# A change to a kernel

A Trainium2 kernel in raw Bass. Each change is traced through the code before it is run; then its result is given, and at the end why.

## The inputs

The reference program's inputs, by name, type and shape:

~~~text
x: float32 [6250, 128]
src: int32 [106250]
dst: int32 [106250]
edge_weight: float32 [106250]
L0_gnn_W1l: float32 [128, 128]
L0_gnn_b1l: float32 [128]
L0_gnn_W1r: float32 [128, 128]
L0_gnn_W2l: float32 [128, 128]
L0_gnn_b2l: float32 [128]
L0_gnn_W2r: float32 [128, 128]
L1_gnn_W_conv: float32 [128, 64]
L1_gnn_b_conv: float32 [64]
L1_gnn_W_lin: float32 [64, 128]
L1_gnn_b_lin: float32 [128]
L2_gnn_W1: float32 [128, 128]
L2_gnn_b1: float32 [128]
L2_gnn_W2: float32 [128, 128]
L2_gnn_b2: float32 [128]
L3_gnn_batch_ptr: int32 [11]
L3_gnn_W: float32 [3, 4, 128, 128]
L3_gnn_bias: float32 [3, 128]
L3_gnn_gamma: float32 [3, 128]
L3_gnn_beta: float32 [3, 128]
~~~

## The kernel

This version passes the check below. Parts that the changes do not touch are left out, as marked.

~~~python
import concourse.bass as bass
from concourse import mybir
from contextlib import ExitStack
import itertools
F32 = mybir.dt.float32
I32 = mybir.dt.int32
BF16 = mybir.dt.bfloat16
ALU = mybir.AluOpType
ACT = mybir.ActivationFunctionType
P = 128
N, D, E = 6250, 128, 106250
D1 = 64
TILES = -(-N // P)
LAST = N - (TILES - 1) * P
CHUNKS = 832
# ... lines 16 to 21 left out
RING = 64
SUB = 8
BATCH = 4
BODY = 16
GT = 7
# ... lines 27 to 29 left out
HOPS = 3
LAYERS = 3
LINKS = 16
STAGES = 5
assert RING >= AHEAD + 32 and RING >= NQ + TILES - 1 and STEPS % BODY == 0
assert CHUNKS % RING == 0 and TILES % GT == 0
CHP = 36
STP = CHP
# ... lines 38 to 51 stand in the diff
NEAR = 40
# ... lines 53 to 60 stand in the diff
        self.sparse, self.dense, self.lead, self.trail = sparse, dense, lead, trail
        self.ns = sum(sparse)
        assert self.ns + sum(dense) == TILES and not any(w % 2 for w in sparse)
        self.starts = [sum(dense[:k]) for k in range(len(dense) + 1)]
        self.pairs = self.ns // 2
        self.batches = self.pairs * STP // HB
        self.mm = sum(dense) * TILES
        self.beats = self.mm // 11
        order = [(-(-sum(dense[:k + 1]) * TILES * self.beats // self.mm) - 1, 0, self.ns + self.starts[k], w, k)
                 for k, w in enumerate(dense)]
        order += [(self.beat_of(sum(sparse[:q + 1]) // 2 * STP // HB - 1), 1, sum(sparse[:q]), w, q)
                  for q, w in enumerate(sparse)]
        self.order = sorted(order)
        self.ng = len(order)
        self.rank = {(o[1], o[4]): r for r, o in enumerate(self.order)}
        self.turns = [self.order[0][0] + 1]
# ... lines 77 to 82 stand in the diff
        k = sum(self.starts[i] * TILES <= m for i in range(1, len(self.dense)))
        return k, m - self.starts[k] * TILES
    def beat_of(self, batch):
# ... lines 86 to 93 stand in the diff
            q += 1
        return q
# ... lines 96 to 102 stand in the diff
NC = len(CUTS) - 1
AHEAD_OF_ROWS = 90
class Lanes:
    def __init__(self, chunk0, chunk1, lo, hi):
        self.edge0, self.lane, self.lo, self.hi = chunk0 * P, chunk1 - chunk0, lo, hi
        self.width = NEAR + self.lane + NEAR + 1
# ... lines 109 to 115 stand in the diff
GROUP0 = [sum(p.ng for p in SPLITS[:a]) for a in range(STG + 1)]
BATCH0 = [sum(p.batches for p in SPLITS[:a]) for a in range(STG + 1)]
PAIR0 = [sum(p.pairs for p in SPLITS[:a]) for a in range(STG + 1)]
BEAT0 = [sum(p.beats for p in SPLITS[:a]) for a in range(STG + 1)]
UNIT0 = [sum(len(SPLITS[i].dense) * FROM[i].ng for i in range(a)) for a in range(STG + 1)]
DENSE = [(a, k) for a in range(STG) for k in range(len(SPLITS[a].dense))]
SPARSE = [(a, q) for a in range(STG) for q in range(len(SPLITS[a].sparse))]
DENSE_AT = {g: i for i, g in enumerate(DENSE)}
SPARSE_AT = {g: i for i, g in enumerate(SPARSE)}
MOST = max(p.pairs for p in SPLITS)
NS = TILES - 1
RBLOCKS = -(-((TILES + 1) // 2) // RB)
WBLOCKS = -(-MOST // RB)
WINDOW = 40
PAIRS = (TILES + 1) // 2
EDGES = E + 66 * P
# ... lines 132 to 138 stand in the diff
    m = p.beat_of(c // HB) * p.mm // p.beats
    k, m = p.place_of(min(m, p.mm - 1))
    ends = itertools.accumulate(o[3] * p.dense[k] for o in FROM[a].order)
    return k * FROM[a].ng + sum(e <= m for e in ends) - AHEAD_UNITS
def turning(beat):
    return [(a, r) for a in range(STG) if 0 <= beat - BEAT0[a] < 2 * SPLITS[a].beats
            for r in range(SPLITS[a].ng) if BEAT0[a] + SPLITS[a].turns[r] == beat]
def unit_turn(a, k, u):
    return UNIT0[a] + k * FROM[a].ng + u
def ln_turn(a, r):
    return sum(SPLITS[i].ng for i in (1, 2, 4, 7, 10) if i < a) + (r * 2 if a == STG - 1 else r)
def xo_turn(a, r):
    return sum(SPLITS[i].ng for i in (0, 1, 2, 3, 4, 7, 10) if i < a) + r
def turns_back(kind):
    return kind not in (3, 4, "hop3")
def turn_no(a, r):
    return sum(SPLITS[i].ng for i in range(a) if turns_back(KINDS[i])) + r
ROWS = ["L0_gnn_b1l", "L0_gnn_b2l", "L1_gnn_b_lin", "L2_gnn_b1", "L2_gnn_b2"]
SQUARE = ["L0_gnn_W1l", "L0_gnn_W1r", "L0_gnn_W2l", "L0_gnn_W2r"]
def program(nc, A, out):
    ctx = ExitStack()
    with ctx:
# ... lines 161 to 164 left out
        def sem(name):
            return ctx.enter_context(nc.semaphore(name))
# ... lines 167 to 183 left out
        dinv = sb("dinv", [P, 2, TILES])
        dtmp = sb("dtmp", [P, 2, TILES])
        dmask = sb("dmask", [P, 2, TILES])
        ring_f = sb("ring_f", [P, CHP, D])
# ... lines 188 to 202 left out
        f_wgt = sb("f_wgt", [P, MOST * CHP])
        f_dst = sb("f_dst", [P, TILES, SPAN])
        f_win = sb("f_win", [P, MOST, CHP])
# ... lines 206 to 220 left out
        d2sq = sb("d2sq", [P, TILES])
# ... lines 222 to 227 left out
        high_parts = [x[:, :, :].rearrange("p t d -> p (t d)").bitcast(BF16).rearrange("p (t k d) -> p t k d", k=2, d=D)
                      for x in (hcur, acc)]
        ring = rflat[:, 0:RING * D].rearrange("p (r d) -> p r d", d=D)
        tb = rflat[:, RING * D:RING * D + GT * D].rearrange("p (t d) -> p t d", d=D)
# ... lines 232 to 238 stand in the diff
        zin = zz[:, 0:2 * GT, :]
        zT = zz[:, 2 * GT:4 * GT, :]
        zflat = zz[:, :, :].rearrange("p t d -> p (t d)")
        z4 = zz[:, 0:4, :]
        zT4 = [zz[:, 4:8, :], zz[:, 8:12, :]]
        hT4 = [zz[:, 12:16, :], zz[:, 16:20, :]]
# ... lines 245 to 250 left out
        wc = sb("wc", [P, D1])
        twice = sb("twice", [P, D1])
        wlin = sb("wlin", [D1, D])
        bc = sb("bc", [D1, 1])
# ... lines 255 to 263 left out
        iota = sb("iota", [P, P])
# ... lines 265 to 286 left out
        after = [3584 + 7 * sum(p.width for p in LISTS[:i]) for i in range(NC + 1)]
# ... lines 288 to 304 left out
        pwide = pb("pwide", [P, 3072])
# ... lines 306 to 309 left out
        t_bank = [pwide[:, 1024 + i * 512:1536 + i * 512] for i in range(2)]
        o_bank = [pwide[:, 2048 + i * 512:2560 + i * 512] for i in range(2)]
        def names(text):
            return [sem(n) for n in text.split()]
# ... lines 314 to 316 left out
        landed = [sem(f"landed{q}") for q in range(NQ)]
# ... lines 318 to 322 left out
        v_group = sem("v_group")
# ... lines 324 to 326 left out
        zeroed_counts, zeroed_weights = ([sem(f"zeroed_{m}{i}") for i in range(ZQ)] for m in ("counts", "weights"))
        back = sem("back")
        norm_rdy, norm_ps, norm_turned, narrow_ps = names("norm_rdy norm_ps norm_turned narrow_ps")
        acc_final = sem("acc_final")
        v_same, e_out, lanes_free, w_nat = names("v_same e_out lanes_free w_nat")
# ... lines 332 to 342 stand in the diff
        ACC0 = BATCH
        STEP0 = RING
        table_v = table.rearrange("(t p) d -> p t d", p=P)
        out_v = out[0:(TILES - 1) * P, :].rearrange("(t p) d -> p t d", p=P)
        class Way:
            steps = STEPS
            chunks = CHUNKS
# ... lines 350 to 385 left out
        def x_of(a):
            return hcur if a % 2 == 0 else acc
# ... lines 388 to 395 left out
        def tiles_v(a):
            return tables[a % 2].rearrange("(t p) d -> p t d", p=P)
# ... lines 398 to 405 left out
        def uses_h(kind):
            return kind in (0, 1, "hop1")
        block = ctx.enter_context(nc.Block())
        @block.sync
        def _(sp):
# ... lines 411 to 417 left out
            def lane_load(to, a, p):
                whole_ = min((E - p.edge0) // p.lane, P)
                rest, n, at = E - p.edge0 - whole_ * p.lane, NEAR + 1, NEAR + p.lane
                rows_ = a[p.edge0:p.edge0 + whole_ * p.lane].rearrange("(p t) -> p t", t=p.lane)
                sp.dma_start(to[0:whole_, NEAR:at], rows_).then_inc(lanes_in, 16)
                ahead = min(whole_ + 1, P)
                rows_ahead = a[p.edge0 - p.lane:p.edge0 + (ahead - 1) * p.lane].rearrange("(p t) -> p t", t=p.lane)
                sp.dma_start(to[0:ahead, 0:NEAR], rows_ahead[:, p.lane - NEAR:p.lane]).then_inc(lanes_in, 16)
                if whole_ == P:
                    rows_ = a[p.edge0 + p.lane:p.edge0 + (P + 1) * p.lane].rearrange("(p t) -> p t", t=p.lane)
                    sp.dma_start(to[:, at:at + n], rows_[:, 0:n]).then_inc(lanes_in, 16)
                    return
                sp.dma_start(to[0:whole_ - 1, at:at + n], rows_[1:whole_, 0:n]).then_inc(lanes_in, 16)
                last = a[E - rest:E].rearrange("(p t) -> p t", p=1)
                sp.dma_start(to[whole_ - 1:whole_, at:at + min(rest, n)], last[:, 0:min(rest, n)]).then_inc(lanes_in, 16)
                sp.dma_start(to[whole_:whole_ + 1, NEAR:NEAR + rest], last).then_inc(lanes_in, 16)
# ... lines 434 to 443 left out
            for to, a, tail in ((e_dst, d, pad_i), (e_src, s, zflat.bitcast(I32)), (e_wgt, w, zflat)):
                sp.dma_start(to[0:E].rearrange("(p e) -> p e", p=50), a.rearrange("(p e) -> p e", p=50)).then_inc(e_out, 16)
                sp.dma_start(to[E:EDGES].rearrange("(p e) -> p e", p=P), tail[:, 0:66]).then_inc(e_out, 16)
            sp.dma_start(xres[:, 0:TILES - 1, :],
                         A["x"][0:(TILES - 1) * P, :].rearrange("(t p) d -> p t d", p=P)).then_inc(in_x, 16)
            sp.dma_start(xres[0:LAST, TILES - 1, :], A["x"][(TILES - 1) * P:N, :]).then_inc(in_x, 16)
            def load_h():
                sp.dma_start(hcur[:, 0:TILES - 1, :],
                             A["x"][0:(TILES - 1) * P, :].rearrange("(t p) d -> p t d", p=P)).then_inc(in_h, 16)
                sp.dma_start(hcur[0:LAST, TILES - 1, :], A["x"][(TILES - 1) * P:N, :]).then_inc(in_h, 16)
            def fast():
                wait_zeroed(sp, zeroed_counts, ZQ, EARLY.zeros_short)
# ... lines 456 to 462 left out
                for a in range(STG):
                    m = weights if a >= STAGES else counts
                    if a == STAGES:
                        sp.wait_ge(scattered[NC], LISTS[NC].lane * 16)
                    for k, w in enumerate(SPLITS[a].dense):
                        if a == 0 and k in CUTS:
                            sp.wait_ge(scattered[CUTS.index(k)], LISTS[CUTS.index(k)].lane * 16)
                        of = m[k * P:(k + 1) * P, :].rearrange("p (b n) -> p b n", n=512)
                        for u in range(FROM[a].ng):
                            n = unit_turn(a, k, u)
                            first, nb = FROM[a].order[u][2], FROM[a].order[u][3]
                            if a == STAGES and n < UNIT0[a] + SLOTS:
                                sp.wait_ge(unit_used, UNIT0[a])
                                sp.wait_ge(batch_done, BATCH0[a])
                            elif n >= SLOTS:
                                sp.wait_ge(unit_used, n - SLOTS + 1)
                            if a == STG - 1 and k == 0 and u == SLOTS:
                                sp.dma_start(x_of(a + 1)[:, :, :], x_kept).then_inc(f_back, 16)
                            to = (room_short if a < STAGES else room)[:, n % SLOTS, 0:nb * w * P].rearrange("p (b n) -> p b n", b=nb)
                            sp.dma_start(to, of[:, first:first + nb, 0:w * P]).then_inc(unit_in[n % SLOTS], 16)
                sp.wait_ge(f_out, (LATE.ng + (LATE.dense[-1] > 1)) * 16)
            def whole(way):
# ... lines 485 to 522 left out
                sp.dma_start(out[(TILES - 1) * P:N, :], acc[0:LAST, TILES - 1, :]).then_inc(out_done, 16)
# ... lines 524 to 526 left out
        def _(pool):
            pool.iota(iota_i[:, :], pattern=[[1, P]], base=0, channel_multiplier=0).then_inc(g_const, 1)
            pool.iota(ci[:, :], pattern=[[P, CG]], base=0, channel_multiplier=1).then_inc(g_const, 1)
            pool.iota(step_i, pattern=[[1, STEPS]], base=0, channel_multiplier=0).then_inc(g_const, 1)
# ... lines 531 to 535 left out
            for c in range(CHP):
                pool.memset(lows[:, :, c:c + 1], float(LOWS[c])).then_inc(g_lows, 1)
            def scatter(which, i):
                m = (weights if which == NC else counts).rearrange("s (n a) -> (s n) a", a=1)
                pool.indirect_dma_start(
                    out=m, out_offset=bass.IndirectOffsetOnAxis(ap=lane_idx[which][:, i:i + 1], axis=0),
                    in_=lane_val[which][:, i:i + 1], in_offset=None).then_inc(scattered[which], 16)
# ... lines 543 to 556 left out
            def fast():
                for i in range(AHEAD_OF_ROWS, LISTS[0].lane):
                    scatter(0, i)
                for which in range(1, NC):
                    pool.wait_ge(lanes_ready, which + 1)
                    wait_zeroed(pool, zeroed_counts, ZQ, 4 * CUTS[which + 1])
                    for i in range(LISTS[which].lane):
                        scatter(which, i)
                pool.wait_ge(lanes_ready, NC + 1)
                assert sum(QUOTA) == LISTS[NC].lane
                for a, p in enumerate(SPLITS):
                    rows_from = A["x"] if a == 0 else tables[a % 2]
                    if a:
                        pool.wait_ge(rows_out, GROUP0[a] * 16)
                    if a == 0:
# ... lines 572 to 581 stand in the diff
                                                in_offset=bass.IndirectOffsetOnAxis(ap=f_src[:, c:c + 1], axis=0)
                                                ).then_inc(chunk_in[slot], 16)
                        while a < STAGES and put * p.pairs * CHP < (c + 1) * (QUOTA[a] - WINDOW):
                            scatter(NC, sum(QUOTA[:a]) + put)
                            put += 1
                    while a < STAGES and put < QUOTA[a]:
                        scatter(NC, sum(QUOTA[:a]) + put)
# ... lines 589 to 623 left out
        def _(act):
# ... lines 625 to 628 left out
            act.dma_start(bc[:, :], A["L1_gnn_b_conv"].rearrange("(n a) -> n a", a=1)).then_inc(in_w, 16)
# ... lines 630 to 632 left out
            for i, n in enumerate(ROWS):
                act.dma_start(rows[:, i, :], A[n].partition_broadcast(P)).then_inc(in_w, 16)
            for i, n in enumerate(("bias", "gamma", "beta")):
# ... lines 636 to 638 left out
            zero_short(act, EARLY, counts, zeroed_counts, ZQ)
            def root_degrees():
                act.wait_ge(v_steps, 2)
                act.activation(dtmp[:, :, :], dtmp[:, :, :], ACT.Sqrt).then_inc(a_deg, 1)
            def fast():
# ... lines 644 to 652 stand in the diff
                bank = pstep[SPARSE_AT[a, k] % 2] if sparse_ else dense_bank[DENSE_AT[a, k] % 2]
                if sparse_:
                    act.wait_ge(batch_done, BATCH0[a] + sum(p.sparse[:k + 1]) // 2 * STP // HB)
                else:
                    act.wait_ge(unit_used, unit_turn(a, k + 1, 0))
                zT = zT4[G % 2][:, 0:w, :].rearrange("p t d -> p (t d)")
                if G >= 2:
                    act.wait_ge(lin_done, G - 1)
# ... lines 661 to 703 stand in the diff
                if a == STG - 1:
                    act.wait_ge(f_var, ln_turn(a, r) + 2)
                    act.activation(sd[:, 0:w], sd[:, 0:w], ACT.Sqrt).then_inc(f_sd, 1)
                    act.wait_ge(fin_rdy, r + 1)
                    if first + w == TILES:
                        act.dma_start(out[(TILES - 1) * P:N, :], x_to[0:LAST, TILES - 1, :]).then_inc(f_out, 16)
# ... lines 710 to 717 stand in the diff
                    act.activation(zT, t_bank[0][:, 0:w * P], ACT.Copy).then_inc(norm_turned, 1)
                act.wait_ge(xo_rdy, xo_turn(a, r) + 1)
                if kind in (0, 1, 2, 3):
                    act.dma_start(tiles_v(a + 1)[:, cols, :], t4[G % 2][:, 0:w, :]).then_inc(rows_out, 16)
                    return
                for j in range(w):
                    ins = act.activation(x_to[:, first + j, :], xres[:, first + j, :], ACT.Copy,
                                         scale=dinv[:, 1, first + j:first + j + 1])
                ins.then_inc(x_rdy, 1)
                if kind == 4:
                    act.dma_start(x_kept[:, cols, :], xres[:, cols, :]).then_inc(f_kept, 16)
                act.wait_ge(x_rdy, G + 1)
                act.dma_start(tiles_v(a + 1)[:, cols, :], x_to[:, cols, :]).then_inc(rows_out, 16)
# ... lines 731 to 735 left out
            def dense(way, a, kind, layer):
                if kind == 0:
                    act.wait_ge(v_tabs, 1)
                    wait_zeroed(act, zeroed_counts, ZQ, EARLY.zeros_short)
                def quarter(a, it, q):
                    act.wait_ge(pe_step, way.step(a) + it * RING + ((q + 1) * NQ - RING))
                    act.sem_inc(act_go, 1)
                    act.activation(stage[:, q * NQ:(q + 1) * NQ], src_idx[:, bass.ds(it * RING + q * NQ, NQ)],
                                   ACT.Copy).then_inc(idx_staged, 1)
# ... lines 745 to 756 left out
                scale = scale_of(kind)
                def scaled(g):
                    for j in range(GT):
                        ins = act.activation(zin[:, j, :], acc[:, bass.ds(g * GT + j, 1), :], ACT.Copy,
                                             scale=scale[:, bass.ds(g * GT + j, 1)])
# ... lines 762 to 765 left out
                def transposed(g):
                    act.wait_ge(zt_ps, a * GROUPS + g + 1)
                    act.sem_inc(act_go, 1)
                    for lo in range(0, n, 4):
                        hi = min(lo + 4, n)
                        last = act.activation(zT[:, lo:hi, :].rearrange("p t n -> p (t n)"),
                                              pT[:, lo * P:hi * P], ACT.Copy)
                    last.then_inc(zt_ready, 1)
                def hidden(g):
                    if kind == 2:
                        act.wait_ge(h64_ps, g + 1)
                        act.sem_inc(act_go, 1)
                        for lo, hi in ((0, 4), (4, 7)):
                            last = act.activation(zT[0:D1, GT + lo:GT + hi, :].rearrange("p t n -> p (t n)"),
                                                  pT[0:D1, lo * P:hi * P], ACT.Relu, bias=bc[:, :])
                        last.then_inc(h64_ready, 1)
                def norm(g):
                    first = {1: 0, 2: 1, 4: 2}.get(kind)
# ... lines 784 to 809 left out
        def _(pe):
# ... lines 811 to 820 left out
            for i in range(4):
                last = pe.transpose(pstep[0][:, i * P:(i + 1) * P], wraw[:, i, :], ident[:, :])
            last.then_inc(p_tabs, 1)
            slots = [pe.alloc_register(f"pe_slot{j}") for j in range(BODY)]
            def tables_and_degrees():
                pe.wait_ge(fast_rows, 2 * RBLOCKS * 16)
                pe.wait_ge(v_walk, 1)
                for k in range(RBLOCKS):
# ... lines 829 to 831 left out
                    last = pe.transpose(pwide[:, 1536 + at:1536 + at + n], rows_w[0:n, k, :], ident[0:n, 0:n])
                    if k * RB < MOST:
                        at = 1024 + (k + 1) * RB * CHP
                        last = pe.transpose(pwide[:, at:at + n], rows_sf[0:n, k, :], ident[0:n, 0:n])
# ... lines 836 to 842 left out
            def general():
# ... lines 844 to 848 left out
                for s in range(CG):
                    n = min(P, STEPS - s * P)
                    for k in range(CG):
                        last = pe.matmul(pT[0:n, 1024 + s:1025 + s], ge[:, k, s * P:s * P + n], ones[:, 0:1],
# ... lines 853 to 855 left out
                for k in range(CG):
                    last = pe.transpose(pO[:, k * P:(k + 1) * P], snat[:, k, :], ident[:, :])
                last.then_inc(p_tabs, 1)
                pe.wait_ge(v_walk, 2)
                for k in range(CG):
                    last = pe.transpose(pT[:, k * P:(k + 1) * P], dstep[:, k, :], ident[:, :])
                last.then_inc(p_tabs, 1)
                for k in range(CG):
                    last = pe.transpose(pT[:, 1024 + k * P:1024 + (k + 1) * P], wstep[:, k, :], ident[:, :])
# ... lines 865 to 878 left out
            def step(way, a, it, j, gathers):
                if j % BATCH == 0:
                    pe.wait_ge(hot_ready, way.built(a) + it * (BODY // BATCH) + (j // BATCH + 1))
                    pe.wait_ge(acc_done, way.added(a) + it * BODY + (j - (BATCH - 1)))
# ... lines 883 to 885 left out
                slot = pe.snap(slots[j], min_val=0, max_val=RING - 1)
                pe.matmul(pstep[j // BATCH % 2][:, j % BATCH * D:(j % BATCH + 1) * D], hot[:, j, :],
                          ring[:, bass.ds(slot, 1), :], start=True, stop=True).then_inc(pe_step, 1)
# ... lines 889 to 912 left out
            def batches(beat):
# ... lines 914 to 947 left out
            def sweep(a, p, m):
# ... lines 949 to 955 left out
                first, nb, n = FROM[a].order[u][2], FROM[a].order[u][3], unit_turn(a, k, u)
                bank = dense_bank[at % 2]
                begins, ends = done == 0, done == w * (TILES - 1)
                if begins and at >= 2:
                    b, kb = DENSE[at - 2]
                    pe.wait_ge(z_done, GROUP0[b] + SPLITS[b].rank[0, kb] + 1)
                if o == 0 and j == 0:
                    if k == 0 and a:
                        pe.wait_ge(x_rdy, GROUP0[a - 1] + u + 1)
                    pe.wait_ge(unit_in[n % SLOTS], (n // SLOTS + 1) * 16)
                own = KINDS[a] in (2, 3, 4)
# ... lines 967 to 979 left out
                if o == nb - 1:
                    ins.then_inc(unit_used, 1)
            def selves(a, bank, first, w, shared=False):
                for i in range(w):
                    parts = parts_of(a)
                    for k, part in enumerate(parts):
                        ins = pe.matmul(bank[:, i * P:(i + 1) * P], part[:, first + i, :], ident_short[:, :], start=False,
                                        stop=i == w - 1 and k == len(parts) - 1, skip_group_check=shared)
                return ins
            def edges(a, p, batch, n):
                pair, i = divmod(batch * HB + n, STP)
                q = p.group(pair)
                first, w, at = sum(p.sparse[:q]), p.sparse[q], SPARSE_AT[a, q]
                low = (2 * pair - first) * P + LOWS[i]
                bank = pstep[at % 2]
# ... lines 995 to 1007 stand in the diff
                    ins.then_inc(batch_done, 1)
            def turned(a, r):
                G, first, w = GROUP0[a] + r, SPLITS[a].order[r][2], SPLITS[a].order[r][3]
                pe.wait_ge(z_done, G + 1)
                if uses_h(KINDS[a]) and (r or KINDS[a] == 1):
                    pe.wait_ge(po_done, G)
                for j in range(w):
                    z = zT4[G % 2][:, j, :]
                    if KINDS[a] == 2:
                        ins = pe.matmul(t_bank[0][:, j * D1:(j + 1) * D1], z, twice[:, :], start=True, stop=True)
                    elif KINDS[a] not in (0, 1):
                        ins = pe.transpose(t_bank[0][:, j * P:(j + 1) * P], z, ident[:, :])
                if uses_h(KINDS[a]):
# ... lines 1021 to 1027 left out
                ins.then_inc(f_zt_ps, 1)
            def hidden(a, r):
                w = SPLITS[a].order[r][3]
                pe.wait_ge(f_zt_done, turn_no(a, r) + 1)
                for j in range(w):
                    ins = pe.transpose(t_bank[1][0:D1, j * P:(j + 1) * P], z4[:, j, 0:D1], ident[:, :])
                ins.then_inc(f_h_ps, 1)
            def mixed(a, r):
                G, w, kind = GROUP0[a] + r, SPLITS[a].order[r][3], KINDS[a]
                layer = (a - STAGES) // HOPS
                pe.wait_ge(z_done, G + 1)
                if uses_h(kind):
                    pe.wait_ge(f_zt_done, turn_no(a, r) + 1)
                if kind == 2:
                    pe.wait_ge(f_h_done, r + 1)
# ... lines 1043 to 1060 left out
            def dense(way, a, kind, layer):
# ... lines 1062 to 1064 left out
                with pe.Fori(0, GROUPS) as g:
                    pe.wait_ge(z_ready, a * GROUPS + g + 1)
                    pe.sem_inc(pe_go, 1)
                    for j in range(n):
                        last = pe.transpose(pT[:, j * P:(j + 1) * P], zin[:, j, :], ident[:, :])
                    last.then_inc(zt_ps, 1)
# ... lines 1071 to 1073 left out
                    if kind == 2:
                        zf = zT[:, 0:GT, :].rearrange("p t n -> p (t n)")
                        for lo, hi in ((0, 512), (512, GT * P)):
                            last = pe.matmul(pT[0:D1, lo:hi], wc[:, :], zf[:, lo:hi], start=True, stop=True)
                        last.then_inc(h64_ps, 1)
                        pe.wait_ge(h64_ready, g + 1)
                        pe.sem_inc(pe_go, 1)
                    for j in range(GT):
                        o = pO[:, j * P:(j + 1) * P]
                        z, h = zT[:, j, :], zT[:, GT + j, :]
                        if kind in (0, 1):
                            last = pe.matmul(o, z, w0[:, 2 * kind, :], start=True, stop=False)
                            last = pe.matmul(o, h, w0[:, 2 * kind + 1, :], start=False, stop=True)
                        elif kind == 2:
                            last = pe.matmul(o, zT[0:D1, GT + j, :], wlin[:, :], start=True, stop=True)
                        elif kind in (3, 4):
                            last = pe.matmul(o, z, w2[:, kind - 3, :], start=True, stop=True)
                        else:
# ... lines 1092 to 1094 left out
                            last = pe.matmul(o, z, w3[:, bass.ds(layer * (HOPS + 1) + k, 1), :],
                                             start=(k != 1), stop=True)
                    last.then_inc(o_ps, 1)
# ... lines 1098 to 1102 left out
        def _(dve):
            V = nc.vector
            count = [0]
            def link(ins):
                count[0] += 1
                ins.then_inc(v_chain, 1)
                dve.wait_ge(v_chain, count[0])
# ... lines 1110 to 1128 left out
            def summed(which):
                p, val = LISTS[which], lane_val[which][:, :]
                dst, eq, src, key, mask, lost = lanes[which][0:6]
                mid = slice(NEAR, NEAR + p.lane)
# ... lines 1133 to 1135 left out
                if which < NC:
# ... lines 1137 to 1141 left out
                    V.reduce_sum(same[:, which:which + 1], eq[:, mid], axis=mybir.AxisListType.X).then_inc(v_same, 1)
                    dve.wait_ge(v_same, which + 1)
# ... lines 1144 to 1149 left out
                for k in range(1, NEAR + 1):
# ... lines 1151 to 1157 left out
                    link(V.tensor_tensor(lost[:, mid], lost[:, mid], eq[:, NEAR - k:NEAR - k + p.lane], ALU.add))
            def place(which):
                p, val = LISTS[which], lane_val[which][:, :]
                l_dst, l_dst2, l_src, l_f0, l_f1, l_i5, l_i6 = (v[:, NEAR:NEAR + p.lane] for v in lanes[which][0:7])
                l_si, l_hi, l_di, l_lo = (v.bitcast(I32) for v in (l_dst, l_src, l_i5, l_i6))
                link(V.tensor_scalar(l_f0, l_dst, float(p.hi), None, ALU.is_lt))
                link(V.tensor_scalar(l_f1, l_dst, float(p.lo), None, ALU.is_ge))
                link(V.tensor_tensor(l_f0, l_f0, l_f1, ALU.mult))
                link(V.tensor_scalar(l_i5, l_i5, 0.5, None, ALU.is_lt))
                link(V.tensor_tensor(l_f0, l_f0, l_i5, ALU.mult))
                link(V.tensor_tensor(val, val, l_f0, ALU.mult))
                link(V.tensor_single_scalar(l_lo, step_i[:, 0:p.lane], 255, ALU.bitwise_and))
                link(V.tensor_copy(l_f1, l_lo))
# ... lines 1171 to 1178 stand in the diff
                link(V.tensor_tensor(l_dst, l_dst, l_f1, ALU.add))
                link(V.tensor_scalar(l_src, l_src, spare[:, 0:1], None, ALU.subtract))
                link(V.tensor_tensor(l_src, l_src, l_f0, ALU.mult))
                link(V.tensor_scalar(l_src, l_src, spare[:, 0:1], None, ALU.add))
                link(V.tensor_copy(l_di, l_dst))
# ... lines 1184 to 1189 left out
                link(V.tensor_copy(l_dst2, l_hi))
# ... lines 1191 to 1234 left out
            lo, mid, hi = begun[0:1, 0:2 * full:2], begun[0:1, 1:2 * full:2], begun[0:1, 2:2 * full + 1:2]
# ... lines 1236 to 1311 left out
            def tables():
                dve.wait_ge(fast_rows, 2 * RBLOCKS * 16)
                last = MIX + 3
# ... lines 1315 to 1336 left out
            def degree_walk():
# ... lines 1338 to 1341 left out
                nodes = iota[:, :].rearrange("p (a d) -> p a d", a=1).broadcast_to([P, SPAN, P])
# ... lines 1343 to 1353 left out
            def general():
# ... lines 1355 to 1370 left out
                for k in range(CG):
                    last = V.tensor_scalar(ge[:, k, :], step_f, cf[:, k:k + 1], None, ALU.is_ge)
                last.then_inc(p_walk, 1)
# ... lines 1374 to 1391 left out
                for k in range(CG):
                    last = V.tensor_scalar(dstep[:, k, :], dstep[:, k, :], base_col[:, k:k + 1], None, ALU.subtract)
                last.then_inc(v_walk, 1)
# ... lines 1395 to 1417 left out
            def walk(stepped, added, lo, hi, weighted, to_all, width):
                with dve.Fori(lo, hi) as it:
                    for q in range(0, BODY, 4):
                        dve.load(tiles[q % 8:q % 8 + 4], tile_row[0:1, bass.ds(it * BODY + q, 4)])
                        for j in range(q, q + BATCH):
# ... lines 1423 to 1426 left out
                            if j == q:
                                dve.wait_ge(pe_step, stepped + it * BODY + (j + BATCH))
                            dve.wait_ge(acc_done, added + it * BODY + (j + 1))
                            dve.sem_inc(dve_go, 1)
                            to = to_all[:, bass.ds(tile, 1), :]
# ... lines 1432 to 1434 left out
                dve.wait_ge(acc_done, added + (hi * BODY + 1))
# ... lines 1436 to 1454 left out
            def then(ins):
                fast_count[0] += 1
                ins.then_inc(f_chain, 1)
                dve.wait_ge(f_chain, fast_count[0])
# ... lines 1459 to 1464 left out
            def fast():
                tables()
                dve.wait_ge(in_x, 32)
                for at in range(0, TILES, 7):
                    ins = split_up(lambda k: part_of(0, k)[:, at:at + 7, :], xres[:, at:at + 7, :], first_rest)
                    then(ins)
# ... lines 1471 to 1473 left out
                link(V.tensor_tensor(d2sq[:, :], dinv[:, 1, :], dinv[:, 1, :], ALU.mult))
                dve.sem_inc(fast_go, 1)
                V.memset(lanes[NC][1].bitcast(I32), PAD_DST)
                V.memset(lanes[NC][4].bitcast(I32), 0)
                V.memset(lanes[NC][6], 0.0).then_inc(lanes_free, 1)
                dve.wait_ge(lanes_in, 16 * (LOADS + MORE_LOADS))
# ... lines 1480 to 1507 stand in the diff
                layer = (a - STAGES) // HOPS
                sl = slice(first, first + w)
                xo, tt = xres[:, sl, :], t4[G % 2][:, 0:w, :]
                po = o_bank[G % 2][:, 0:w * P].rearrange("p (t d) -> p t d", d=D)
                if G >= 2:
                    dve.wait_ge(x_rdy, min(G - 1, GROUP0[STG - 1]))
                if kind in (1, 2, 4, "hop2"):
                    row = rows3[:, 0, layer:layer + 1, :] if kind == "hop2" else rows[:, kind:kind + 1, :]
                    then(V.tensor_tensor(xo, xo, row.broadcast_to([P, w, D]), ALU.add))
                if 1 <= G <= GROUP0[STAGES - 1] + 1:
                    dve.wait_ge(rows_out, min(G, GROUP0[STAGES - 1]) * 16)
# ... lines 1519 to 1539 left out
                if kind == "hop1" and layer == 0:
                    dve.wait_ge(f_kept, SPLITS[STAGES - 1].ng * 16)
# ... lines 1542 to 1558 left out
                turn = ln_turn(a, r)
# ... lines 1560 to 1606 left out
            def passed_on_short(a, r, tt, ins):
                first, w = SPLITS[a].order[r][2], SPLITS[a].order[r][3]
                ins.then_inc(xo_rdy, 1)
                dve.wait_ge(xo_rdy, xo_turn(a, r) + 1)
                if a == 1:
                    split_up(lambda k: narrow_part(k)[:, first:first + w, :], tt[:, :, 0:D1]).then_inc(x_rdy, 1)
                else:
                    split_up(lambda k: part_of(a + 1, k)[:, first:first + w, :], tt).then_inc(x_rdy, 1)
                dve.wait_ge(x_rdy, GROUP0[a] + r + 1)
            def spread_of(tt, w, turn):
# ... lines 1617 to 1623 left out
                dve.wait_ge(f_sd, turn + 1)
# ... lines 1625 to 1630 left out
            def dense(way, a, kind, layer):
# ... lines 1632 to 1639 left out
                if kind in (1, 2, 4, "hop2"):
                    row = rows3[:, 0, bass.ds(layer, 1), :] if kind == "hop2" else rows[:, kind:kind + 1, :]
# ... lines 1642 to 1656 left out
                def finished(g):
                    G = a * GROUPS + g
# ... lines 1659 to 1683 left out
                        chained(V.tensor_tensor(t[:, :, :], po, (outacc if kind == "hop3" else xres)[:, sl, :], ALU.add))
# ... lines 1685 to 1749 left out
            def final():
                total = STAGES + LAYERS * HOPS
                for g in range(GROUPS):
                    G = g + total * GROUPS
# ... lines 1754 to 1782 left out
~~~

## The check

Each version is built for the chip and then run in the instruction-level simulator with its race detector on. The run must end, and the outputs must be finite and agree with the reference within bounds. A version can fail by a data race, a semaphore race, a deadlock, NaN or inf, wrong values, a read of memory that it has not written, or a refusal by the build. The simulator fills memory that was never written with NaN and refuses most reads of bytes that still belong to an earlier tile.

## Change 1, to the kernel above

~~~diff
--- before.py
+++ after.py
@@ -38,14 +38,15 @@
 MIX = 16
 BIAS = 16
 RB = 3
-HOTS = 27
+RS = 24
+PB = 4
 HB = 3
 WIN = 64
 LOWS = [min(max((15 * c - 56) >> 1, 0), 2 * P - WIN) for c in range(CHP)]
 LEAD, TRAIL = 6, 8
 GAP = 4
 FAR = 8
-QUOTA = [32, 154, 72, 142, 132]
+QUOTA = [34, 164, 77, 152, 140]
 SLOTS = 6
 UNIT = 4
 ZQ = 2
@@ -53,8 +54,8 @@
 WIDE = 680
 WALK = 15
 STG = 14
-FH = 5
-assert STP % HB == 0 and HOTS % HB == 0 and 2 * MIX + 4 == CHP
+SOON = 3
+assert STP % HB == 0 and RS % HB == 0 and 2 * MIX + 4 == CHP
 KINDS = [0, 1, 2, 3, 4] + ["hop1", "hop2", "hop3"] * LAYERS
 class Split:
     def __init__(self, sparse, dense, lead=LEAD, trail=TRAIL, gap=GAP, last=GAP):
@@ -77,6 +78,8 @@
         for o in self.order[1:-1]:
             self.turns.append(max(o[0] + 1, self.turns[-1] + gap))
         self.turns.append(max(self.order[-1][0] + 1, self.turns[-1] + last))
+        self.ends = [o[0] for o in self.order]
+        self.ends_turned = [max(e, t + 1) for e, t in zip(self.ends, [-1] + self.turns)]
         self.zeros = 7 * (len(dense) - 1) + -(-TILES // (28 if dense[-1] == 1 else 7))
         self.zeros_short = 4 * len(dense)
     def place_of(self, m):
@@ -86,8 +89,10 @@
         return self.lead + batch * (self.beats - self.lead - self.trail) // self.batches
     def batches_by(self, beat):
         return sum(self.beat_of(i) <= beat for i in range(self.batches))
-    def moved_on(self, r):
-        return min(self.batches_by(self.turns[r] + 1), self.batches) + FH
+    def batches_at(self, beat):
+        return [i for i in range(self.batches) if self.beat_of(i) == beat]
+    def groups_at(self, beats, beat):
+        return [r for r in range(self.ng) if beats[r] == beat]
     def group(self, pair):
         q = 0
         while sum(self.sparse[:q + 1]) <= 2 * pair:
@@ -96,7 +101,7 @@
 PARTS = 3
 FIRST = Split([4, 4], [4] * 9 + [3, 2], 108, -6)
 EARLY = Split([4, 4], [4] * 9 + [3, 2], 12, 8)
-LATE = Split([4, 4, 4, 4, 2], [4] * 7 + [3], 9, -2, last=2)
+LATE = Split([4, 4, 4, 4], [4] * 7 + [3, 2], 9, -2, last=2)
 SECOND = Split([4, 4], [4] * 9 + [3, 2], 12, 8, FAR, FAR)
 SPLITS = [FIRST, SECOND] + [EARLY] * 3 + [LATE] * 9
 CUTS = [0, 3, 7, len(EARLY.dense)]
@@ -109,7 +114,7 @@
         assert NEAR < self.lane <= self.edge0
 LISTS = [Lanes(chunk0, chunk1, (EARLY.ns + 4 * CUTS[i]) * P, min((EARLY.ns + 4 * CUTS[i + 1]) * P, N))
          for i, (chunk0, chunk1) in enumerate(((132, 347), (334, 619), (607, CHUNKS)))]
-LISTS.append(Lanes(300, CHUNKS, LATE.ns * P, N))
+LISTS.append(Lanes(265, CHUNKS, LATE.ns * P, N))
 LOADS = 6 * (NC - 1) + 10 + 2 * NC
 MORE_LOADS = 15
 FROM = [SPLITS[max(a - 1, 0)] for a in range(STG)]
@@ -132,7 +137,8 @@
 BOUNDS = [(max(0, 17 * P * n - 1500) // (P * P), min((17 * P * n + 1500) // (P * P), CG - 1)) for n in range(1, TILES)]
 SPAN = CHP - WALK
 WB = SPAN // HB
-assert SPAN % HB == 0 and HOTS * WIN <= (SPAN - 7) * P and SPAN >= MIX + 3 and SPAN >= BODY
+assert SPAN % HB == 0 and PB * HB * (WIN + P) <= 2 * (SPAN - 7) * P and SPAN >= MIX + 3 and SPAN >= BODY
+assert RS + PB * HB <= CHP
 AHEAD_UNITS = 6
 def pace(a, c):
     p = SPLITS[a]
@@ -232,7 +238,11 @@
         t = rflat[:, (RING + GT) * D:(RING + 2 * GT) * D].rearrange("p (t d) -> p t d", d=D)
         stage = sb("stage", [P, RING], I32)
         hot = sb("hot", [P, SPAN, P])
-        windows = hot[:, :, :].rearrange("p s (h d) -> p (s h) d", d=WIN)
+        shorts = hot[:, :, :].rearrange("p s d -> p (s d)").bitcast(BF16)
+        windows = shorts[:, 0:PB * HB * WIN].rearrange("p (s d) -> p s d", d=WIN)
+        row_low = shorts[:, PB * HB * WIN:PB * HB * (WIN + P)].rearrange("p (s d) -> p s d", d=P)
+        row_high, row_mid = (ring_f[:, RS + i * PB * HB // 2:RS + (i + 1) * PB * HB // 2, :].rearrange(
+            "p s d -> p (s d)").bitcast(BF16).rearrange("p (s d) -> p s d", d=P) for i in range(2))
         rest_of = hot[:, SPAN - 7:SPAN, :]
         first_rest = rflat[:, small + TILES * D // 2:small + TILES * D // 2 + 7 * D].rearrange("p (t d) -> p t d", d=D)
         zz = sb("zz", [P, 4 * GT, D])
@@ -332,11 +342,11 @@
         scattered = [sem(f"scattered{i}") for i in range(NC + 1)]
         v_begun, off_ready, fast_rows, p_fast, v_x, in_h, fast_go, parts_rdy = names(
             "v_begun off_ready fast_rows p_fast v_x in_h fast_go parts_rdy")
-        chunk_in = [sem(f"chunk_in{c}") for c in range(CHP)]
+        chunk_in = [sem(f"chunk_in{c}") for c in range(RS)]
         unit_in = [sem(f"unit_in{i}") for i in range(SLOTS)]
-        (unit_used, hot_built, batch_done, x_rdy, rows_out, z_done, f_zt_ps, f_zt_done, f_h_ps, f_h_done,
+        (unit_used, row_high_in, row_parts_in, batch_done, x_rdy, rows_out, z_done, f_zt_ps, f_zt_done, f_h_ps, f_h_done,
          lin_done, po_done, f_var, f_sd, xo_rdy, fin_rdy, f_chain, f_kept, f_back, f_out) = names(
-            "unit_used hot_built batch_done x_rdy rows_out z_done f_zt_ps f_zt_done f_h_ps f_h_done "
+            "unit_used row_high_in row_parts_in batch_done x_rdy rows_out z_done f_zt_ps f_zt_done f_h_ps f_h_done "
             "lin_done po_done f_var f_sd xo_rdy fin_rdy f_chain f_kept f_back f_out")
         pool_go, pe_go, act_go, dve_go, sp_go = names("pool_go pe_go act_go dve_go sp_go")
         DEG = STEPS
@@ -572,10 +582,9 @@
                         wait_zeroed(pool, zeroed_weights, 1, LATE.zeros)
                     put = 0
                     for c in range(p.pairs * CHP):
-                        pair, slot = divmod(c, CHP)
-                        if PAIR0[a] + pair > 0:
-                            freed = (PAIR0[a] + pair - 1) * STP + slot
-                            pool.wait_ge(batch_done, freed // HB + 1)
+                        turn, slot = divmod(PAIR0[a] * CHP + c, RS)
+                        if turn:
+                            pool.wait_ge(row_parts_in, ((turn - 1) * RS + slot) // HB + 1)
                         if a and c % 2 == 0 and pace(a, c) > 0:
                             pool.wait_ge(unit_used, UNIT0[a] + pace(a, c))
                         pool.indirect_dma_start(out=ring_f[:, slot, :], out_offset=None, in_=rows_from[:, :],
@@ -644,9 +653,36 @@
                 root_degrees()
                 act.wait_ge(fast_go, 1)
                 wait_zeroed(act, zeroed_weights, 1, LATE.zeros)
-                for a in range(STG):
-                    for r in range(SPLITS[a].ng):
-                        post(a, r)
+                for a, p in enumerate(SPLITS):
+                    for b in range(-SOON, p.turns[-1] + 2):
+                        for batch in p.batches_at(b + SOON):
+                            high_rows(a, batch)
+                        if not turns_back(KINDS[a]):
+                            for r in p.groups_at(p.ends, b):
+                                sums_out(a, r)
+                        if turns_back(KINDS[a]):
+                            for r in p.groups_at(p.turns, b):
+                                turned_out(a, r)
+                        for r in p.groups_at(p.turns, b - 1):
+                            if KINDS[a] == 2:
+                                hidden_out(a, r)
+                            moved_out(a, r)
+                        if turns_back(KINDS[a]):
+                            for r in p.groups_at(p.ends_turned, b):
+                                sums_out(a, r)
+            def high_rows(a, batch):
+                n = BATCH0[a] + batch
+                (turn, slot), at = divmod(n * HB, RS), n % PB * HB
+                if n >= PB:
+                    act.wait_ge(batch_done, n - PB + 1)
+                for i in range(HB):
+                    act.wait_ge(chunk_in[slot + i], (turn + 1) * 16)
+                    if a >= STAGES:
+                        ins = act.activation(row_high[:, at + i, :], ring_f[:, slot + i, :], ACT.Copy,
+                                             scale=f_wgt[:, batch * HB + i:batch * HB + i + 1])
+                if a < STAGES:
+                    ins = act.activation(row_high[:, at:at + HB, :], ring_f[:, slot:slot + HB, :], ACT.Copy)
+                ins.then_inc(row_high_in, 1)
             def sums_out(a, r):
                 G, p = GROUP0[a] + r, SPLITS[a]
                 _, sparse_, first, w, k = p.order[r]
@@ -661,43 +697,43 @@
                 if a <= 2 and G - GROUP0[1] >= 2:
                     act.wait_ge(narrow_ps, min(G - GROUP0[1] - 1, SECOND.ng))
                 act.activation(zT, bank[:, 0:w * P], ACT.Copy).then_inc(z_done, 1)
-            def soon(a, r):
-                p = SPLITS[a]
-                return KINDS[a] in (4, "hop3") and 0 < r < p.ng and p.order[r][0] <= p.turns[r - 1] + 1
-            def post(a, r):
+            def turned_out(a, r):
                 kind, G, p = KINDS[a], GROUP0[a] + r, SPLITS[a]
-                _, sparse_, first, w, k = p.order[r]
+                first, w = p.order[r][2], p.order[r][3]
+                cols = slice(first, first + w)
+                x_to = x_of(a + 1)
+                hT = hT4[G % 2][:, 0:w, :].rearrange("p t d -> p (t d)")
+                act.wait_ge(f_zt_ps, turn_no(a, r) + 1)
+                if kind == 2:
+                    for j in range(w):
+                        ins = act.activation(z4[:, j, 0:D1], t_bank[0][:, j * D1:(j + 1) * D1], ACT.Copy,
+                                             scale=dinv[:, 0, first + j:first + j + 1])
+                    ins.then_inc(f_zt_done, 1)
+                if kind in ("hop1", "hop2"):
+                    for j in range(w):
+                        ins = act.activation(x_to[:, first + j, :], t_bank[0][:, j * P:(j + 1) * P], ACT.Copy,
+                                             scale=d2sq[:, first + j:first + j + 1])
+                    ins.then_inc(x_rdy, 1)
+                if uses_h(kind):
+                    act.activation(hT, t_bank[1][:, 0:w * P], ACT.Copy).then_inc(f_zt_done, 1)
+                elif kind != 2:
+                    act.sem_inc(f_zt_done, 1)
+                if kind in ("hop1", "hop2"):
+                    act.wait_ge(x_rdy, G + 1)
+                    act.dma_start(tiles_v(a + 1)[:, cols, :], x_to[:, cols, :]).then_inc(rows_out, 16)
+            def hidden_out(a, r):
+                w = SPLITS[a].order[r][3]
+                act.wait_ge(f_h_ps, r + 1)
+                act.activation(hT4[(GROUP0[a] + r) % 2][0:D1, 0:w, :].rearrange("p t d -> p (t d)"),
+                               t_bank[1][0:D1, 0:w * P], ACT.Relu, bias=bc[:, :]).then_inc(f_h_done, 1)
+            def moved_out(a, r):
+                kind, G, p = KINDS[a], GROUP0[a] + r, SPLITS[a]
+                first, w = p.order[r][2], p.order[r][3]
                 cols = slice(first, first + w)
                 x_to = x_of(a + 1)
                 zT = zT4[G % 2][:, 0:w, :].rearrange("p t d -> p (t d)")
-                hT = hT4[G % 2][:, 0:w, :].rearrange("p t d -> p (t d)")
-                if not soon(a, r):
-                    sums_out(a, r)
-                if turns_back(kind):
-                    act.wait_ge(f_zt_ps, turn_no(a, r) + 1)
-                    if kind == 2:
-                        for j in range(w):
-                            ins = act.activation(z4[:, j, 0:D1], t_bank[0][:, j * D1:(j + 1) * D1], ACT.Copy,
-                                                 scale=dinv[:, 0, first + j:first + j + 1])
-                        ins.then_inc(f_zt_done, 1)
-                    if kind in ("hop1", "hop2"):
-                        for j in range(w):
-                            ins = act.activation(x_to[:, first + j, :], t_bank[0][:, j * P:(j + 1) * P], ACT.Copy,
-                                                 scale=d2sq[:, first + j:first + j + 1])
-                        ins.then_inc(x_rdy, 1)
-                    if uses_h(kind):
-                        act.activation(hT, t_bank[1][:, 0:w * P], ACT.Copy).then_inc(f_zt_done, 1)
-                    elif kind != 2:
-                        act.sem_inc(f_zt_done, 1)
-                    if kind in ("hop1", "hop2"):
-                        act.wait_ge(x_rdy, G + 1)
-                        act.dma_start(tiles_v(a + 1)[:, cols, :], x_to[:, cols, :]).then_inc(rows_out, 16)
-                if kind == 2:
-                    act.wait_ge(f_h_ps, r + 1)
-                    act.activation(hT4[G % 2][0:D1, 0:w, :].rearrange("p t d -> p (t d)"), t_bank[1][0:D1, 0:w * P],
-                                   ACT.Relu, bias=bc[:, :]).then_inc(f_h_done, 1)
-                if soon(a, r + 1):
-                    sums_out(a, r + 1)
+                if kind in ("hop1", "hop2"):
+                    return
                 if kind in (1, 2, 4, "hop3"):
                     act.wait_ge(f_var, ln_turn(a, r) + 1)
                     act.activation(sd[:, 0:w], sd[:, 0:w], ACT.Sqrt).then_inc(f_sd, 1)
@@ -710,8 +746,6 @@
                         cols = slice(first, TILES - 1)
                     if cols.stop > first:
                         act.dma_start(out_v[:, cols, :], x_to[:, cols, :]).then_inc(f_out, 16)
-                    return
-                if kind in ("hop1", "hop2"):
                     return
                 if kind == 1:
                     act.wait_ge(norm_ps, r + 1)
@@ -995,13 +1029,14 @@
                 begins, ends = 2 * pair == first and i == 0, 2 * pair + 2 == first + w and i == STP - 1
                 own = KINDS[a] in (2, 3, 4)
                 if n == 0:
-                    pe.wait_ge(hot_built, BATCH0[a] + batch + 1)
+                    pe.wait_ge(row_parts_in, BATCH0[a] + batch + 1)
                 if begins and at >= 2:
                     b, qb = SPARSE[at - 2]
                     pe.wait_ge(z_done, GROUP0[b] + SPLITS[b].rank[1, qb] + 1)
-                pe.wait_ge(chunk_in[i], (PAIR0[a] + pair + 1) * 16)
-                one, row = windows[:, ((BATCH0[a] + batch) * HB + n) % HOTS, :], ring_f[:, i, :]
-                ins = pe.matmul(bank[:, low:low + WIN], row, one, start=begins, stop=ends and not own, skip_group_check=True)
+                at_ = ((BATCH0[a] + batch) * HB + n) % (PB * HB)
+                for k, rows_ in enumerate((row_high, row_mid, row_low)):
+                    ins = pe.matmul(bank[:, low:low + WIN], rows_[:, at_, :], windows[:, at_, :], start=begins and k == 0,
+                                    stop=ends and not own and k == 2, skip_group_check=True)
                 if ends and own:
                     ins = selves(a, bank, first, w, True)
                 if n == HB - 1:
@@ -1171,8 +1206,9 @@
                 apart = float(CUTS[which] * 512) if which < NC else 0.0
                 link(V.tensor_scalar(l_f1, l_f1, spare[:, 1:2], apart, ALU.add, ALU.add))
                 link(V.tensor_scalar(l_dst, l_dst, float(-(LATE if which == NC else EARLY).ns * P), None, ALU.add))
-                if which == NC - 1:
-                    link(V.tensor_scalar(l_dst2, l_dst, float(EARLY.starts[-2] * P), float(P), ALU.is_ge, ALU.mult))
+                if which >= NC - 1:
+                    wider = float((LATE if which == NC else EARLY).starts[-2] * P)
+                    link(V.tensor_scalar(l_dst2, l_dst, wider, float(P), ALU.is_ge, ALU.mult))
                     link(V.tensor_tensor(l_dst, l_dst, l_dst2, ALU.add))
                 link(V.tensor_tensor(l_dst, l_dst, l_f1, ALU.subtract))
                 link(V.tensor_tensor(l_dst, l_dst, l_f0, ALU.mult))
@@ -1480,28 +1516,32 @@
                 summed(NC)
                 place(NC)
                 for a, p in enumerate(SPLITS):
-                    for batch in range(p.batches):
-                        n = BATCH0[a] + batch
-                        if n >= HOTS // HB:
-                            dve.wait_ge(batch_done, n - HOTS // HB + 1)
-                        for i in range(HB):
-                            ins = one_hot(a, batch * HB + i)
-                        ins.then_inc(hot_built, 1)
-                        due(n)
-                for n in range(BATCH0[STG], BATCH0[STG] + FH + 1):
-                    due(n)
-            def due(n):
-                for a, p in enumerate(SPLITS):
-                    for r in range(p.ng):
-                        if BATCH0[a] + p.moved_on(r) == n:
+                    for b in range(-SOON, p.turns[-1] + 2):
+                        for batch in p.batches_at(b + SOON):
+                            row_parts(a, batch)
+                        for r in p.groups_at(p.turns, b - 1):
                             post(a, r)
-            def one_hot(a, s):
-                pair, c = divmod(s, CHP)
-                to, at = windows[:, (BATCH0[a] * HB + s) % HOTS, :], f_win[:, pair, c:c + 1]
+            def row_parts(a, batch):
+                n, (pair, c) = BATCH0[a] + batch, divmod(batch * HB, CHP)
+                slot, at = n * HB % RS, n % PB * HB
+                rows_, high = ring_f[:, slot:slot + HB, :], row_high[:, at:at + HB, :]
+                mid, low = row_mid[:, at:at + HB, :], row_low[:, at:at + HB, :]
+                if n >= PB:
+                    dve.wait_ge(batch_done, n - PB + 1)
+                places = f_win[:, pair, c:c + HB].rearrange("p (s a) -> p s a", a=1).broadcast_to([P, HB, WIN])
+                nodes = iota[:, 0:WIN].rearrange("p (a d) -> p a d", a=1).broadcast_to([P, HB, WIN])
+                V.tensor_tensor(windows[:, at:at + HB, :], nodes, places, ALU.is_equal)
+                dve.wait_ge(row_high_in, n + 1)
                 if a < STAGES:
-                    return V.tensor_scalar(to, iota[:, 0:WIN], at, None, ALU.is_equal)
-                return V.tensor_scalar(to, iota[:, 0:WIN], at, f_wgt[:, pair * CHP + c:pair * CHP + c + 1],
-                                       ALU.is_equal, ALU.mult)
+                    ins = V.tensor_tensor(rows_, rows_, high, ALU.subtract)
+                else:
+                    for i in range(HB):
+                        ins = V.scalar_tensor_tensor(rows_[:, i, :], rows_[:, i, :],
+                                                     f_wgt[:, batch * HB + i:batch * HB + i + 1], high[:, i, :],
+                                                     ALU.mult, ALU.subtract)
+                then(ins)
+                then(V.tensor_copy(mid, rows_))
+                V.tensor_tensor(low, rows_, mid, ALU.subtract).then_inc(row_parts_in, 1)
             def post(a, r):
                 kind, G = KINDS[a], GROUP0[a] + r
                 first, w = SPLITS[a].order[r][2], SPLITS[a].order[r][3]
~~~

### Trace

1. The diff, in order:
 - Constants: HOTS and FH leave; RS=24, PB=4 and SOON=3 arrive; QUOTA grows.
 - Split: `ends`, `ends_turned`, `batches_at` and `groups_at` replace `moved_on`.
 - LATE becomes 16 sparse and 33 dense tiles; `LISTS[NC]` starts at chunk 265.
 - Buffers: `windows` and `row_low` in `hot`; `row_high` and `row_mid` in `ring_f[24:36]`.
 - Semaphores: `chunk_in` 24 instead of 36, `hot_built` out, `row_high_in` and `row_parts_in` in.
 - Pool: 24-slot gather ring.
 - ScalarE: a beat schedule with `high_rows`; post is split into turned, hidden and moved parts.
 - PE `edges`: three bf16 matmuls per chunk.
 - VectorE: `place` widens for NC; `row_parts` replaces `one_hot`.

2. Sizes. SPAN=36-15=21, so `hot` has 10752 B per partition. Its first 14 rows, 7168 B, lie below `rest_of`. `windows` takes 12*64*2=1536 B and `row_low` 3072 B, 4608 in all. `row_high` and `row_mid` take six 512 B slots each: 24..29 and 30..35. Gathers use 0..23. No overlap. The new parts in `hot` lie inside the 6912 B the old fp32 windows used.

3. LATE: 4*4+28+3+2=49 tiles. There are 8 pairs, 96 batches, `mm` = 33*49=1617 and 147 beats. ng stays 4+9=13. The last dense width is 2, so `LATE.dense[-1] > 1` expects 14 output DMAs; the last group issues one for tile 48 and one for `first:TILES-1`. The count matches.

4. List NC: lane=832-265=567 and QUOTA sums 34+164+77+152+140=567. Width is 648. Loads: 72330//567=127, rest 321, so the same five-DMA branch as with 532 (67850//532=127). Node 2048 at 17 edges per node is edge 34816, chunk 272; 265 leaves 896 edges of margin. In `place`, `starts[-2]`=31, so columns from 31*128 move up one tile to position 32, which is group 8 times 4, the address that `m[k * P:(k + 1) * P, :]` reads. `l_dst2` is a lane view already used as scratch for NC-1, and `tensor_copy(l_dst2, l_hi)` rewrites it afterwards. The size of `weights`, the lane buffer and the copies for MOST=8 are left out.

5. Gather ring. Chunk g has slot g%24. For g=24, turn=1, and Pool waits `row_parts_in` 1: batch 0 split. For g=50, turn 2, slot 2: (24+2)//3+1=9, so batch 8, holding chunk 26, is split. The last, g=3311: turn 137, slot 23, wait (136*24+23)//3+1=1096, batch 1095 with chunk 3287. That increment sits on VectorE's last read of the slot, and VectorE has waited `row_high_in`, so ScalarE's read is finished too. Each `chunk_in[slot]` has one DMA in flight, waited as (turn+1)*16; no mixed 16s.

6. Part buffers. Batch n uses set n%4. Both writers wait `batch_done` n-3, so batch n-4 is finished on PE. Could ScalarE overwrite `row_high` while VectorE still reads set n-4? PE ran n-4 only after `row_parts_in` n-3, which follows VectorE's last read. Closed by `pe.wait_ge(row_parts_in, BATCH0[a] + batch + 1)`. At n=0 ScalarE writes `ring_f[24:30]` after `chunk_in[0]` fired, hence after Pool's `lanes_ready` wait, the guard the old gathers into those slots had. VectorE writes `row_mid` after `row_high_in`, so it inherits the same order.

7. Same-engine order on VectorE. The Trainium skill (VectorE page) says DRAIN does not make a read-after-write safe. `rows_` to `mid` and `mid` to `low` each have `then(...)`. The three `scalar_tensor_tensor` have one wait on the last; the queue is strict FIFO and the third completes last. `windows` precedes the final increment in the same queue.

8. Arithmetic. high=bf16(row*w), the rest is row*w-high in fp32, mid its bf16, low the remainder: about 24 bits. `f_wgt[:, batch * HB + i]` stays below 288. Weights moved from the window to the row once, and windows for a>=STAGES are plain 0/1. Matmul: stationary [128,128] and moving [128,64], both bf16, into fp32 PSUM; orientation as before. `start=begins and k == 0` clears once; the first write to later columns overwrites and mid and low then add.

9. Schedule of LATE. Group ends are 17,35,42,53,71,77,89,106,112,124,138,146,147. Turns are 18,36,43,54,72,78,90,107,113,125,139,147,149. `ends_turned` equals the ends except the last, max(147,148)=148. Each is below its turn, so `sums_out` precedes `turned_out`, and it never precedes `moved_out` of the previous group: at equal b the moved loop comes first. SECOND: group 5 ends at 89, the previous turn is 89, so 90 and then turn 97; last turn 187. For kinds without turning, sums may go before the previous move, as `soon` allowed.

10. Can ScalarE or VectorE block PE? At beat b they prepare batches of beat b+3 and need batch n-4. Spacing is 140/96 in LATE, so n-4 is at least 5 beats earlier, at most b-2. FIRST (80/48) and EARLY (162/48) are wider. PE at b-2 needs only work that both engines queued earlier. Stage ends: FIRST's loop runs to b=188, beat 6 of SECOND, whose first batch (beat 12) is prepared at 9. LATE runs to 150, beat 3, and the next batch (beat 9) is prepared at 6. The last LATE batch has beat 9+138=147, inside the range.

11. Pacing. `high_rows` now waits on gathers, which wait on `unit_used`. For a batch at beat t the wait is for six units fewer than are complete by 11t steps of `mm`. The smallest six consecutive units, with w=2, cover (4+4+4+3+2+4)*2=42 steps of `mm`, so the awaited unit ends within beat t-4, before PE needs ScalarE's steps of t-3. No cycle.

12. Inside a post, kind 1 is tightest: `moved_out` waits `norm_ps` with batches prepared only through turns+4. The beat at which PE makes that transpose is left out. If it came later than turns+4 and a batch fell between, there would be a hang; nothing printed shows that. `hidden_out` waits at turns+1, with three beats prepared past it.

13. Removed lines. With the final stage's `return` the old hop return merges, and `moved_out` now returns early for hop1 and hop2, whose `rows_out` DMA is in `turned_out`. VectorE's `post` waits `rows_out` min(G, ...), met by the earlier `moved_out`. Every printed wait on `hot_built` is replaced.

14. Weighing: no fault is found in the printed lines. The riskiest new access is ScalarE's write of `row_high` over set n-4, closed by `batch_done` at n-3 together with PE's `row_parts_in` wait. What remains is a hang from the unseen kind 1 beat, then wrong values or unwritten data from unseen users of MOST or the lane layout. The forecast is a pass.

Verdict before the run: it passes the check (chance of passing: 70 in 100).

### Result

The version passed the check. It also gave the right result on a Trainium2 chip.

## Why change 1 passed

A near version failed with a data race:

~~~text
PsumBankConflict: PSUM bank conflict (core 0): PE WRITE(pwide) and the earlier Activation READ(pwide) both use PSUM bank 4, partitions 0-31, and nothing orders them: the earlier instruction is Activation instruction #1368 and engine PE is only synchronized with Activation instructions through #1366.
Prior Instruction I-28539 : ACT Activation out=[dt.float32@acc_set+6144:[[6272, 128], [1, 128]]] in=[dt.float32@pwide_set+1152:[[3072, 128], [1, 128]], 0, dt.float32@d2sq_set+48:[[49, 128], [1, 1]], 0] func=ActivationFunctionType.Copy  update:S[x_rdy]++1
[cut]
~~~

From that version to this one:

~~~diff
--- before.py
+++ after.py
@@ -80,4 +80,5 @@
         self.turns.append(max(self.order[-1][0] + 1, self.turns[-1] + last))
         self.ends = [o[0] for o in self.order]
+        self.ends_turned = [max(e, t + 1) for e, t in zip(self.ends, [-1] + self.turns)]
         self.zeros = 7 * (len(dense) - 1) + -(-TILES // (28 if dense[-1] == 1 else 7))
         self.zeros_short = 4 * len(dense)
@@ -657,6 +658,7 @@
                         for batch in p.batches_at(b + SOON):
                             high_rows(a, batch)
-                        for r in p.groups_at(p.ends, b):
-                            sums_out(a, r)
+                        if not turns_back(KINDS[a]):
+                            for r in p.groups_at(p.ends, b):
+                                sums_out(a, r)
                         if turns_back(KINDS[a]):
                             for r in p.groups_at(p.turns, b):
@@ -666,4 +668,7 @@
                                 hidden_out(a, r)
                             moved_out(a, r)
+                        if turns_back(KINDS[a]):
+                            for r in p.groups_at(p.ends_turned, b):
+                                sums_out(a, r)
             def high_rows(a, batch):
                 n = BATCH0[a] + batch
~~~

The easiest place to break was `t_bank[0]` in a hop stage. In `turned`, PE always waits for `z_done` G+1; the further `po_done` wait needs `uses_h(KINDS[a]) and (r or KINDS[a] == 1)`, and `uses_h` is false for hop2, so hop2 has only the first wait. That wait covers ScalarE's reads of the previous group only if `sums_out` of the next group is queued after `turned_out`.

In LATE, rank 11 (dense, tiles 47 and 48) turns at beat 147, and rank 12 (sparse) ends at 147. The near version ran `sums_out` for all kinds before `turned_out` at the same beat. The message fits: the read is `pwide_set+1152`, `t_bank[0]` with j=1, scaled by `d2sq_set+48`, tile 48, updating `x_rdy`. PE is synchronized through #1366, likely rank 12's copy, and #1368 is the second of the two reads after it.

`ends_turned` gives max(147, 147+1)=148, and the turning kinds call `sums_out` last in the beat, so `z_done` then follows the reads. The deciding rule is the code's wait order. The PSUM page adds that PE and ScalarE in one bank and quadrant at the same time collide on the chip. The old per-group `post` kept the order, since `soon` excluded turning kinds. The chip run passed.

The trace in hindsight. Step 9 computed the deciding numbers, ends 146 and 147, turn 147, and `ends_turned` 148, but used them for `sums_out` against `moved_out`. It never named `t_bank[0]` or the `z_done` wait that protects it, so the riskiest read was not closed.

Step 9 is false in "as `soon` allowed" for kind 3: `soon` returned true only for 4 and "hop3". Under EARLY, kind 3 now sums rank 5 at beat 89, before rank 4's move at 90.

Step 12's hang doubt rested on left-out PE beats; step 4 left the `weights` and lane-buffer sizes open. The pass settles these for this version.

To carry over. When per-group work on one engine is rescheduled by beats, check for each reused PSUM bank that the semaphore admitting its next writer is still raised after the last read, including where one group ends at the beat in which the previous one turns.
